# A change to a kernel

A Trainium2 kernel in raw Bass. Each change is traced through the code before it is run; then its result is given, and at the end why.

## The inputs

From the reference program:

~~~python
kernel_name = 'mk_flamingo_gated_d2_seqx_r4_5016f5'
~~~

The reference program's inputs, by name, type and shape:

~~~text
x: float32 [8, 256, 512]
ctx_2048: float32 [8, 256, 512]
g_xattn: float32 [2]
g_ffn: float32 [2]
L0_xattn_Wh: float32 [4, 128, 128]
L0_xattn_wg_w: float32 [512, 512]
L0_xattn_wo_w: float32 [512, 512]
L0_xattn_gn_gamma: float32 [512]
L0_xattn_gn_beta: float32 [512]
L0_ffn_W_up: float32 [512, 512]
L0_ffn_W_down: float32 [512, 512]
L0_ffn_W_gate: float32 [8, 512]
L0_ffn_W_expert: float32 [512, 512]
L1_ffn_w_gate: float32 [512, 64]
L1_ffn_w_shared_up: float32 [512, 256]
L1_ffn_w_shared_down: float32 [128, 512]
L1_ffn_w_up: float32 [64, 512, 128]
L1_ffn_w_down: float32 [64, 64, 512]
~~~

## The kernel

This version passes the check below. Parts that the changes do not touch are left out, as marked.

~~~python
from contextlib import ExitStack
import numpy as np
import concourse.bass as bass
from concourse import mybir
F32 = mybir.dt.float32
BF16 = mybir.dt.bfloat16
U32 = mybir.dt.uint32
ALU = mybir.AluOpType
ACT = mybir.ActivationFunctionType
AX = mybir.AxisListType
P = 128
NB, S, D = 8, 256, 512
T = S // P
NT = NB * T
KC = D // P
# ... lines 16 to 21 left out
E1, HE, TOPK, CAP = 64, 64, 6, 256
HT = CAP // P
HC = 2 * HT
# ... lines 25 to 29 left out
PAIRS = E1 // 2
# ... lines 31 to 38 left out
def build(nc, io, out):
# ... lines 40 to 42 left out
    xs_d = dram("xs_d", (E1 * CAP, D))
# ... lines 44 to 46 left out
    with ExitStack() as outer:
        def sem(name):
            return outer.enter_context(nc.semaphore(name))
        def sb(name, shape, dt=F32, ctx=outer):
            return ctx.enter_context(nc.sbuf_tensor(name, shape, dt))
# ... lines 52 to 65 left out
        with ExitStack() as mid:
# ... lines 67 to 83 left out
            drams = dict(xnT_d=xnT_d, v_d=v_d, xs_d=xs_d, y_d=y_d, acc_d=acc_d,
                         ids_d=ids_d, w_in=[sem(f"w_in{u}") for u in range(4)],
                         gate_in=sem("gate_in"), wo_in=sem("wo_in"), ffn_in=sem("ffn_in"), route_in=sem("route_in"))
# ... lines 87 to 89 left out
def since(eng, s, n):
    if n > 0:
        eng.wait_ge(s, n)
def pair_weights(v):
    flat = [v[n][:, :, :].rearrange("p k d -> p (k d)") for n in ("wo", "wupT", "wdnT", "wexp")]
    size = 2 * KC * 2 * HE
    return [f[:, 0:size].rearrange("p (e k n) -> p e k n", e=2, k=KC) for f in flat], [f[:, size:size + D] for f in flat]
def load_pair(eng, io, wu, wd, w_in, p):
    u = p % len(wu)
    eng.dma_start(wu[u], io["wu"][p, :, :].rearrange("p (e k n) -> p e k n", e=2, k=KC)).then_inc(w_in[u], 16)
    eng.dma_start(wd[u], io["wd"][p, :, :]).then_inc(w_in[u], 16)
# ... lines 101 to 105 left out
def setup_and_scores(nc, io, outer, v):
    ident, ident16, ones32, ones16, before16 = (v[n] for n in "ident ident16 ones32 ones16 before16".split())
    mhalf, iota_e, tok_f, tg_x, tg_f, AT = (v[n] for n in "mhalf iota_e tok_f tg_x tg_f AT".split())
    xnT_d, v_d, ids_d = (v[n] for n in "xnT_d v_d ids_d".split())
    with ExitStack() as ctx:
        sem = lambda n: outer.enter_context(nc.semaphore(n))
        sb = lambda n, s, d=F32: ctx.enter_context(nc.sbuf_tensor(n, s, d))
        ps = lambda n, s, d=F32: ctx.enter_context(nc.psum_tensor(n, s, d))
# ... lines 114 to 130 left out
        pX = ps("a_pX", [P, KC * S])
        pY = ps("a_pY", [P, KC * S])
        pS = [ps(f"a_pS{k}", [P, 512]) for k in range(3)]
        gates_in, wh_in, mask_in = sem("gates_in"), sem("wh_in"), sem("mask_in")
        ids_zeroed, pool_c, zero_set, tg_done = sem("ids_zeroed"), sem("pool_c"), sem("zero_set"), sem("tg_done")
        gram_mm, gram_ok = sem("gram_mm"), sem("gram_ok")
        x_in = [sem(f"ax_in{u}") for u in range(2)]
        cT_in = [sem(f"acT_in{u}") for u in range(2)]
        x_free, cT_free = sem("ax_free"), sem("acT_free")
        chain, var_ok, rstd_ok, xn_ok = sem("a_chain"), sem("a_var"), sem("a_rstd_s"), sem("a_xn_s")
        xT_mm, xT_ok, q_mm, q_ok, v_mm, v_ok, s_mm = (sem("a_" + n) for n in "xT_mm xT_ok q_mm q_ok v_mm v_ok s_mm".split())
        stored = [sem(f"a_stored{u}") for u in range(2)]
        sc_chain, at_done, passed = sem("a_sc_chain"), sem("a_at_done"), sem("a_passed")
        block = ctx.enter_context(nc.Block())
        @block.sync
        def _(sp):
# ... lines 147 to 177 left out
            last = NB // 2 - 1
            for u in range(2):
                store(last, 2 * last + u, u)
# ... lines 181 to 211 left out
        def _(act):
# ... lines 213 to 217 left out
            nc.scalar.activation(gram[:, :, :], pX[:, 0:H0 * P].rearrange("p (h e) -> p h e", h=H0), ACT.Copy).then_inc(gram_ok, 1)
            A = nc.scalar.activation
            def turned(i, u, c):
                if not (isinstance(i, int) and 2 * i + c < 2):
                    act.wait_ge(stored[u], (i + c // 2) * 32)
                act.wait_ge(xT_mm, at(i, c, 3))
                A(xnT[u][:, :, :], pX[:, :].rearrange("p (k s) -> p k s", k=KC), ACT.Copy).then_inc(xT_ok, 1)
            def valued(i, u):
                act.wait_ge(v_mm, at(i, u))
                A(val[u][:, :, :], pY[:, :].rearrange("p (t d) -> p t d", t=T), ACT.Copy).then_inc(v_ok, 1)
            def queried(i, u):
                act.wait_ge(q_mm, at(i, u))
                A(qT[:, :, :], pX[:, :].rearrange("p (k s) -> p k s", k=KC), ACT.Copy).then_inc(q_ok, 1)
            turned(0, 0, 0)
            with act.Fori(0, NB // 2 - 1) as i:
                for u in range(2):
                    queried(i, u)
                    valued(i, u)
                    turned(i, 1 - u, u + 1)
            queried(NB // 2 - 1, 0)
            valued(NB // 2 - 1, 0)
            turned(NB // 2 - 1, 1, 1)
# ... lines 240 to 242 left out
        def _(dve):
# ... lines 244 to 250 left out
            with dve.Fori(0, NB // 2) as i:
                for u in range(2):
# ... lines 253 to 255 left out
                    for t in range(T):
                        last = nc.vector.bn_stats(st[:, t, :], xin[u][:, t, :])
                    link(last, chain, base)
                    for t in range(T):
                        last = nc.vector.bn_aggr(mv[:, t, :], st[:, t, :])
                    link(last, chain, base)
# ... lines 262 to 264 left out
                    for t in range(T):
                        last = nc.vector.tensor_scalar(xn[u][:, t, :], xin[u][:, t, :], mv[:, t, 0:1], rstd[:, t:t + 1], ALU.subtract, ALU.mult)
                    link(last, chain, base)
# ... lines 268 to 273 left out
            for j in range(2):
                nc.vector.tensor_tensor(AT[:, 0, 2 * j:2 * j + 2, :], pS[j][:, :].rearrange("p (h s) -> p h s", h=2),
                                        mask[:, 0, 2 * j:2 * j + 2, :], ALU.mult).then_inc(sc_chain, 1)
            nc.vector.tensor_tensor(AT[:, 1, :, P:S], pS[2][:, :].rearrange("p (h s) -> p h s", h=H0),
                                    mask[:, 1, :, P:S], ALU.mult).then_inc(sc_chain, 1)
            computed = [lambda t: t[:, 0, :, :], lambda t: t[:, 1, :, P:S]]
            for j, part in enumerate(computed):
                dve.wait_ge(sc_chain, 2 + j)
                nc.vector.scalar_tensor_tensor(out=part(mask), in0=part(AT), scalar=-1.0, in1=part(AT), op0=ALU.mult, op1=ALU.max).then_inc(at_done, 1)
# ... lines 283 to 287 left out
        def _(pe):
            mm = nc.tensor.matmul
# ... lines 290 to 292 left out
            for h in range(H0):
                last = mm(pX[:, h * P:(h + 1) * P], whT[:, h, :], whT[:, h, :], start=True, stop=True)
            last.then_inc(gram_mm, 1)
            pe.wait_ge(zero_set, 1)
            for k in range(3):
                mm(pS[k][:, :], zeros[:, 0:P], zeros[:, :], start=True, stop=False, skip_group_check=True)
            pe.wait_ge(pool_c, 8)
            pe.wait_ge(gram_ok, 1)
            def turn(i, u, c):
                pe.wait_ge(xn_ok, at(i, c))
                for t in range(T):
                    for k in range(KC):
                        last = nc.tensor.transpose(pX[:, k * S + t * P:k * S + (t + 1) * P], xn[u][:, t, k * P:(k + 1) * P], ident[:, :])
                last.then_inc(xT_mm, 1)
            def values(i, u):
                pe.wait_ge(cT_in[u], i * 16 + 16)
                pe.wait_ge(v_ok, at(i, u))
                for t in range(T):
                    for h in range(H0):
                        last = mm(pY[:, t * D + h * P:t * D + (h + 1) * P], cT[u][:, h, t * P:(t + 1) * P], wh[:, h, :], start=True, stop=True)
                last.then_inc(v_mm, 1)
            def queries(i, u):
                pe.wait_ge(xT_ok, at(i, u))
                for h in range(H0):
                    last = mm(pX[:, h * S:(h + 1) * S], gram[:, h, :], xnT[u][:, h, :], start=True, stop=True)
                last.then_inc(q_mm, 1)
            def scores(i, u):
                for h in range(H0):
                    mm(pS[h // 2][:, (h % 2) * S:(h % 2 + 1) * S], cT[u][:, h, 0:P], qT[:, h, :], start=False, stop=False, skip_group_check=True)
                    last = mm(pS[2][:, h * P:(h + 1) * P], cT[u][:, h, P:S], qT[:, h, P:S], start=False, stop=False, skip_group_check=True)
                last.then_inc(cT_free, 1)
# ... lines 324 to 341 left out
            for k in range(3):
                last = mm(pS[k][:, :], zeros[:, 0:P], zeros[:, :], start=False, stop=True, skip_group_check=True)
            last.then_inc(s_mm, 1)
ORDER = [(u.split("+")[0], int(u.split("+")[1])) for u in """
F.out0+0 T.sum1a+2 T.Q7+2 F.stats+0 F.out1+0 T.V4+2 T.sum1b+2 T.S0+1 T.V5+2 F.norm+0 R.up+3 T.cT+1 T.S1+1 R.shared+3
# ... lines 347 to 352 left out
""".split()]
NW = 3
NP = 4
RELEASES = {
# ... lines 357 to 362 left out
    "R.turnA": ("x4T_ok", 2, 1), "R.turnB": ("x4T_ok", 2, 2), "R.gates": ("eg_ok", 1, 1), "R.up": ("shT_ok", 1, 1),
# ... lines 364 to 366 left out
def schedule():
    last = max(lag for _, lag in ORDER)
    return [(name, s - lag) for s in range(NB + last) for name, lag in ORDER if 0 <= s - lag < NB]
# ... lines 370 to 389 left out
def main_loop(nc, io, outer, v):
    with ExitStack() as ctx:
        sem = lambda n: outer.enter_context(nc.semaphore(n))
        sb = lambda n, s, d=F32: ctx.enter_context(nc.sbuf_tensor(n, s, d))
        ps = lambda n, s, d=F32: ctx.enter_context(nc.psum_tensor(n, s, d))
        ident, ident16, ones32, ones16, before16 = (v[n] for n in "ident ident16 ones32 ones16 before16".split())
        mhalf, iota_e, tok_f, tg_x, tg_f, AT = (v[n] for n in "mhalf iota_e tok_f tg_x tg_f AT".split())
        wg, wo, wupT, wdnT, wexp, wg0, wg1, wsu, wsd = (v[n] for n in "wg wo wupT wdnT wexp wg0 wg1 wsu wsd".split())
        gamma, beta, comb_all, iota_k, zero, addr, tokk = (v[n] for n in "gamma beta comb_all iota_k zero addr tokk".split())
        xnT_d, v_d, xs_d, y_d, acc_d, ids_d, w_in = (v[n] for n in "xnT_d v_d xs_d y_d acc_d ids_d w_in".split())
# ... lines 400 to 408 left out
        hT = sb("f_hT", [P, KC, S])
# ... lines 410 to 447 left out
        quad = ps("quad", [P, G, D])
        work = [ps(f"work{k}", [P, D]) for k in range(NW)]
        pV = ps("t_pV", [P, D])
# ... lines 451 to 454 left out
        for name in (
                "o_mm", "nT_mm", "gate_mm", "x1_mm", "x2T_mm", "lg_mm", "up_mm", "ex_mm", "dn_mm",
# ... lines 457 to 465 left out
            W[name] = sem("b_" + name)
        block = ctx.enter_context(nc.Block())
        @block.sync
        def _(sp):
# ... lines 470 to 473 left out
            def f_keys(b):
                since(sp, W["st_mm"], 8 * (b - 1))
                sp.dma_start(key[b % 2][:, :, :], io["ctx"][b, :, :].rearrange("(t p) d -> p t d", p=P)).then_inc(W[f"key_in{b % 2}"], 16)
            def t_values(b):
                since(sp, W["pv_mm"], 8 * b)
# ... lines 479 to 483 left out
            def first_pairs():
                for n in ("x1_mm", "up_mm", "ex_mm", "dn_mm"):
                    sp.wait_ge(W[n], 2 * NB)
                wu, wd = pair_weights(v)
                for p in range(len(wu)):
                    load_pair(sp, io, wu, wd, w_in, p)
# ... lines 490 to 499 left out
        def _(pool):
# ... lines 501 to 511 left out
            def sum_up(g, n):
                s = KC * g + n
                def stage(b):
                    pool.wait_ge(W["exp_ok"], 8 * b + s + 1)
                    if n == 1:
                        since(pool, W["z_mm"], 2 * b + g)
# ... lines 518 to 525 left out
            def add(g):
                def stage(b):
                    pool.wait_ge(W["att_ok"], 2 * b + g + 1)
                    since(pool, W[f"accst{b % 2}"], 16 * (b // 2))
                    g_.tensor_tensor(acc[b % 2][:, g, :], xs[b % 2][:, g, :], att[:, :], ALU.add).then_inc(W["x3_ok"], 1)
                return stage
            def send_rows(n):
                def stage(b):
                    if n == 0:
                        pool.wait_ge(W["route_ok"], b + 1)
                        if b == 0:
                            pool.wait_ge(W["xs_zero"], 16 * PAIRS)
                    per = T * TOPK // 4
                    for j in range(n * per, (n + 1) * per):
                        t, k = j // TOPK, j % TOPK
                        g_.indirect_dma_start(out=xs_d, out_offset=bass.IndirectOffsetOnAxis(ap=xaddr[b % 2][:, t, k:k + 1], axis=0),
                                              in_=normR[b % 2][:, t, :], in_offset=None, bounds_check=E1 * CAP - 1,
# ... lines 543 to 567 left out
        def _(act):
            A = nc.scalar.activation
            act.preload_act_table(ACT.Exp)
            def f_affine(half):
                def stage(b):
# ... lines 573 to 576 left out
                    for j in range(2):
                        k = 2 * half + j
                        done = A(hT[:, k, :], p[:, j, :], ACT.Identity, bias=beta[:, k:k + 1], scale=gamma[:, k:k + 1])
                    done.then_inc(W["yT_ok"], 1)
                return stage
            def f_turn2(half):
                def stage(b):
                    act.wait_ge(W["x2T_mm"], 2 * b + half + 1)
                    A(normT[:, 2 * half:2 * half + 2, :], halves(bank(f"F.turn2{'AB'[half]}", b)), ACT.Copy).then_inc(W["x2T_ok"], 1)
                return stage
            def f_best(b):
                act.wait_ge(W["gap_ok"], b + 1)
                A(egap[:, :, :], gap[:, :, :], ACT.Exp).then_inc(W["egap_ok"], 1)
            def f_up(half):
                def stage(b):
                    act.wait_ge(W["up_mm"], 2 * b + half + 1)
                    A(hT[:, 2 * half:2 * half + 2, :], halves(bank(f"F.up{'AB'[half]}", b)), ACT.Relu).then_inc(W["uT_ok"], 1)
                return stage
            def rows_of(g):
                def stage(b):
                    act.wait_ge(W["mT_mm"], 2 * b + g + 1)
                    A(mrow[g][:, :], bank(f"T.M{g}", b)[:, :].bitcast(BF16)[:, 0:D], ACT.Copy).then_inc(W["mrow_ok"], 1)
                return stage
            def exps(s):
                g, n = s // KC, s % KC
                def stage(b):
                    e = 8 * b + s
                    since(act, W["pv_mm"], e - NP + 1)
                    before = 2 * b + g - 1
                    since(act, W["sum_ok"], 3 * before + (1, 1, 2, 3)[n])
                    act.wait_ge(W["st_mm"], e + 1)
                    A(probs[s % NP][:, :, :], quad[:, :, :], ACT.Exp, scale=SCALE1).then_inc(W["exp_ok"], 1)
                return stage
            def keep(g):
                def stage(b):
                    act.wait_ge(W["pv_mm"], 8 * b + 4 * g + 4)
                    since(act, W["x3_ok"], 2 * b + g)
                    A(att[:, :], pV[:, :], ACT.Copy).then_inc(W["kept_ok"], 1)
                return stage
            def r_turn(half):
                def stage(b):
                    act.wait_ge(W["x4T_mm"], 2 * b + half + 1)
                    A(normRT[:, 2 * half:2 * half + 2, :], halves(bank(f"R.turn{'AB'[half]}", b)), ACT.Copy).then_inc(W["x4T_ok"], 1)
                return stage
            def r_gates(b):
                act.wait_ge(W["gt_mm"], b + 1)
                A(eg[:, :, :], bank("R.gates", b)[:, 0:T * E1].rearrange("p (t e) -> p t e", t=T), ACT.Exp, scale=-1.0).then_inc(W["eg_ok"], 1)
            def r_up(b):
                act.wait_ge(W["su_mm"], b + 1)
                A(es[:, :], bank("R.up", b)[:, S:2 * S], ACT.Exp, scale=-1.0).then_inc(W["es_ok"], 1)
# ... lines 627 to 630 left out
            fills = [(xs_d, p, "xs_zero") for p in range(PAIRS)] + [(y_d, p, "y_zero") for p in range(NB * S * TOPK // (P * HC))]
# ... lines 632 to 637 left out
            stages = {"F.turnA": f_affine(0), "F.turnB": f_affine(1), "F.turn2A": f_turn2(0), "F.turn2B": f_turn2(1), "F.best": f_best,
                      "F.upA": f_up(0), "F.upB": f_up(1), "T.M0": rows_of(0), "T.M1": rows_of(1), "T.V3": keep(0), "T.V7": keep(1),
                      "R.turnA": r_turn(0), "R.turnB": r_turn(1), "R.gates": r_gates, "R.up": r_up}
# ... lines 641 to 650 left out
        def _(dve):
# ... lines 652 to 669 left out
            def f_norm(b):
                dve.wait_ge(W["f_rstd_ok"], 3 * b + 1)
                for t in range(T):
                    V.tensor_scalar(norm[:, t, :], bank(f"F.out{t}", b)[:, :], mvF[:, t, 0:1], rstdF[:, t:t + 1],
                                    ALU.subtract, ALU.mult).then_inc(W["n_ok"], 1)
            def f_gate(half):
                def stage(b):
                    dve.wait_ge(W["yT_ok"], 2 * b + half + 1)
                    dve.wait_ge(W["gate_mm"], 2 * b + half + 1)
                    V.scalar_tensor_tensor(out=zT[:, 2 * half:2 * half + 2, :], in0=halves(bank(f"F.gate{'AB'[half]}", b)), scalar=0.0,
                                           in1=hT[:, 2 * half:2 * half + 2, :], op0=ALU.max, op1=ALU.mult).then_inc(W["zT_ok"], 1)
                return stage
            def f_res1(t):
                def stage(b):
# ... lines 684 to 686 left out
                    V.scalar_tensor_tensor(out=xs[b % 2][:, t, :], in0=bank(f"F.x1{'ab'[t]}", b)[:, :], scalar=tg_x[:, 0:1],
                                           in1=xin[:, t, :], op0=ALU.mult, op1=ALU.add).then_inc(W["x1_ok"], 1)
# ... lines 689 to 695 left out
            def f_norm2(b):
                dve.wait_ge(W["f_rstd_ok"], 3 * b + 2)
                for t in range(T):
                    ins = V.tensor_scalar(norm[:, t, :], xs[b % 2][:, t, :], mvF[:, t, 0:1], rstdF[:, t:t + 1], ALU.subtract, ALU.mult)
# ... lines 700 to 707 left out
            def f_weight(b):
                dve.wait_ge(W["egap_ok"], b + 1)
                e_ = egap[:, :, 0]
                link("f", V.tensor_scalar(rw[:, 0, :], e_, 1.0, None, ALU.add))
                link("f", V.reciprocal(rw[:, 1, :], rw[:, 0, :]))
                link("f", V.tensor_tensor(rw[:, 2, :], rw[:, 1, :], e_, ALU.mult))
                link("f", V.tensor_tensor(rw[:, 0, :], rw[:, 1, :], rw[:, 2, :], ALU.add))
                link("f", V.tensor_scalar(rw[:, 2, :], rw[:, 0, :], tg_f[:, 0:1], None, ALU.mult))
            def f_expert(t):
                def stage(b):
                    x = xs[b % 2]
                    dve.wait_ge(W["ex_mm"], 2 * b + t + 1)
                    V.scalar_tensor_tensor(out=x[:, t, :], in0=bank(f"F.expert{t}", b)[:, :], scalar=rw[:, 2, t:t + 1],
                                           in1=x[:, t, :], op0=ALU.mult, op1=ALU.add).then_inc(W["e_ok"], 1)
                return stage
            def f_down(t):
                def stage(b):
                    x = xs[b % 2]
                    dve.wait_ge(W["dn_mm"], 2 * b + t + 1)
                    dve.wait_ge(W["e_ok"], 2 * b + t + 1)
                    V.scalar_tensor_tensor(out=x[:, t, :], in0=bank(f"F.down{t}", b)[:, :], scalar=tg_f[:, 0:1], in1=x[:, t, :],
                                           op0=ALU.mult, op1=ALU.add).then_inc(W["x2_ok"], 1)
# ... lines 730 to 736 left out
            def f_norm3(b):
                dve.wait_ge(W["f_rstd_ok"], 3 * b + 3)
                for t in range(T):
                    ins = V.tensor_scalar(qry[b % 2][:, t, :], xs[b % 2][:, t, :], mvF[:, t, 0:1], rstdF[:, t:t + 1], ALU.subtract, ALU.mult)
                ins.then_inc(W["q_ok"], 1)
            def maxima(n):
                g, m = n // KC, n % KC
                def stage(b):
                    dve.wait_ge(W["s_mm"], 8 * b + n + 1)
                    if m == 0:
                        since(dve, W["nmp_ok"], 2 * b + g - 1)
                    V.tensor_reduce(nmx[g][:, m, :], quad[:, :, :], axis=AX.X, op=ALU.max, negate=True).then_inc(W["mx_ok"], 1)
                return stage
            def parts(g):
                def stage(b):
                    dve.wait_ge(W["mx_ok"], 8 * b + KC * (g + 1))
                    dve.wait_ge(W["zero_ok"], 1)
                    since(dve, W["mT_mm"], 2 * b + g)
# ... lines 755 to 760 left out
            def attended(g):
                def stage(b):
                    dve.wait_ge(W["z_mm"], 2 * b + g + 1)
                    blocks = rsum.rearrange("p (b r) -> p b r", r=HD)
                    since(dve, W["att_ok"], 2 * b + g)
# ... lines 766 to 770 left out
                    V.scalar_tensor_tensor(out=att[:, :], in0=att[:, :], scalar=tg_x[:, 1:2], in1=rsum,
                                           op0=ALU.mult, op1=ALU.mult).then_inc(W["att_ok"], 1)
# ... lines 773 to 779 left out
            def r_norm(b):
                dve.wait_ge(W["r_rstd_ok"], b + 1)
                since(dve, W[f"xscat{b % 2}"], 16 * T * TOPK * (b // 2))
                since(dve, W["x4T_mm"], 2 * b)
                for t in range(T):
                    ins = V.tensor_scalar(normR[b % 2][:, t, :], acc[b % 2][:, t, :], mvR[:, t, 0:1], rstdR[:, t:t + 1], ALU.subtract, ALU.mult)
                ins.then_inc(W["x4n_ok"], 1)
            def r_shared(b):
                p = bank("R.up", b)
# ... lines 789 to 791 left out
                link("r", V.tensor_tensor(es[:, :], p[:, S:2 * S], shT[:, :], ALU.mult))
                V.tensor_tensor(shT[:, :], p[:, 0:S], es[:, :], ALU.mult).then_inc(W["shT_ok"], 1)
            def r_down(t):
                def stage(b):
                    dve.wait_ge(W["sd_mm"], 2 * b + t + 1)
                    V.scalar_tensor_tensor(out=acc[b % 2][:, t, :], in0=bank(f"R.down{t}", b)[:, :], scalar=tg_f[:, 1:2],
                                           in1=acc[b % 2][:, t, :], op0=ALU.mult, op1=ALU.add).then_inc(W["acc_ok"], 1)
# ... lines 799 to 825 left out
            def r_slots(b):
# ... lines 827 to 829 left out
                for t in range(T):
                    ins = V.tensor_tensor(ohp[:, t, :, :], onehot[:, t, :, :],
                                          post[:, t, :].unsqueeze(1).broadcast_to([P, TOPK, E1]), ALU.mult)
                link("r", ins)
                link("r", V.tensor_reduce(pos[:, :, :], ohp[:, :, :, :], axis=AX.X, op=ALU.add))
            def r_places(b):
                fits, high, a_, b_, c_, d_, r_ = (small[:, k, :, :] for k in range(7))
                u = b % 2
                V.tensor_scalar(fits, pos[:, :, :], float(CAP), None, ALU.is_lt)
                V.tensor_scalar(high, pos[:, :, :], float(P), None, ALU.is_ge)
                V.scalar_tensor_tensor(out=r_, in0=topf[:, :, :], scalar=float(CAP), in1=pos[:, :, :], op0=ALU.mult, op1=ALU.add)
                link("r", V.tensor_scalar(a_, topf[:, :, :], 2.0, None, ALU.mult))
                link("r", V.scalar_tensor_tensor(out=c_, in0=pos[:, :, :], scalar=float(P), in1=a_, op0=ALU.mult, op1=ALU.add))
                V.scalar_tensor_tensor(out=d_, in0=high, scalar=-float(P * P - 1), in1=c_, op0=ALU.mult, op1=ALU.add)
                link("r", V.tensor_scalar(a_, fits, -SKIP, SKIP, ALU.mult, ALU.add))
                since(dve, W[f"xscat{u}"], 16 * T * TOPK * (b // 2))
                V.tensor_tensor(xaddr[u][:, :, :], r_, a_, ALU.add)
                since(dve, W[f"scat{u}"], 16 * T * TOPK * (b // 2))
                V.tensor_tensor(addr[u][:, :, :], d_, a_, ALU.add)
                link("r", V.tensor_tensor(b_, fits, top[:, :, 0:TOPK], ALU.mult))
# ... lines 850 to 853 left out
                for t in range(T):
                    V.tensor_scalar(comb_all[:, b * T + t, :], b_[:, t, :], wsum[:, 1, t:t + 1], tg_f[:, 1:2], ALU.mult, ALU.mult)
# ... lines 856 to 859 left out
            for t in range(T):
                stages[f"F.gate{'AB'[t]}"] = f_gate(t)
                stages[f"F.x1{'ab'[t]}"] = f_res1(t)
                stages[f"F.expert{t}"] = f_expert(t)
                stages[f"F.down{t}"] = f_down(t)
                stages[f"R.down{t}"] = r_down(t)
# ... lines 866 to 869 left out
        def _(pe):
            mm, tr = nc.tensor.matmul, nc.tensor.transpose
# ... lines 872 to 886 left out
            def by_rows(dst, lhs, w, t):
                for k in range(KC):
                    ins = mm(dst, lhs[:, k, t * P:(t + 1) * P], w[:, k, :], start=(k == 0), stop=(k == KC - 1))
                return ins
            def by_features(dst, w, rhs, half):
                for j in range(2):
                    o = 2 * half + j
                    for k in range(KC):
                        ins = mm(dst[:, j * S:(j + 1) * S], w[:, k, o * P:(o + 1) * P], rhs[:, k, :], start=(k == 0), stop=(k == KC - 1))
                return ins
            def f_out(s):
                def stage(b):
# ... lines 899 to 901 left out
                    for h in range(H0):
                        for t in range(T):
                            ins = mm(dst[:, h * P:(h + 1) * P], AT[:, t, h, s * P:(s + 1) * P],
# ... lines 905 to 912 left out
            def f_gate(half):
                def stage(b):
# ... lines 915 to 918 left out
                    by_features(open_bank(f"F.gate{'AB'[half]}", b), wg, xnT, half).then_inc(W["gate_mm"], 1)
# ... lines 920 to 940 left out
            def f_up(half):
                def stage(b):
                    pe.wait_ge(W["x2T_ok"], 2 * b + 2)
                    by_features(open_bank(f"F.up{'AB'[half]}", b), wupT, normT, half).then_inc(W["up_mm"], 1)
# ... lines 945 to 950 left out
            def f_down(t):
                def stage(b):
                    pe.wait_ge(W["uT_ok"], 2 * b + 2)
                    by_rows(open_bank(f"F.down{t}", b)[:, :], hT, wdnT, t).then_inc(W["dn_mm"], 1)
                return stage
            def scores(n):
                g, m = n // KC, n % KC
                def stage(b):
# ... lines 959 to 962 left out
                    for q in range(G):
                        r = slice(q * HD, (q + 1) * HD)
                        ins = mm(quad[:, q, :], qry[b % 2][r, g, m * P:(m + 1) * P], key[b % 2][r, g, :], start=True, stop=True)
# ... lines 966 to 975 left out
            def shifted(s):
                g, n = s // KC, s % KC
                def stage(b):
# ... lines 979 to 981 left out
                    for q in range(G):
                        r = slice(q * HD, (q + 1) * HD)
                        mm(quad[:, q, :], key[b % 2][r, g, n * P:(n + 1) * P], qry[b % 2][r, g, :], start=True, stop=False)
                    for q in range(G):
                        r = slice(q * HD, q * HD + 3)
                        ins = mm(quad[:, q, :], ones16[r, :], mrow[g][r, :], start=False, stop=True)
                    ins.then_inc(W["st_mm"], 1)
                return stage
            def weighted(s):
                g, n = s // KC, s % KC
                def stage(b):
                    pe.wait_ge(W["exp_ok"], 8 * b + s + 1)
                    if s == 0:
                        pe.wait_ge(W["cT_in"], 16 * (b + 1))
                    if n == 0:
                        since(pe, W["kept_ok"], 2 * b + g)
                    for q in range(G):
                        r = (g * G + q) * HD
                        ins = mm(pV[q * HD:(q + 1) * HD, :], cT[:, n, r:r + HD], probs[s % NP][:, q, :], start=(n == 0), stop=(n == KC - 1))
                    ins.then_inc(W["pv_mm"], 1)
                return stage
            def sums(g):
                def stage(b):
                    dst = open_bank(f"T.Z{g}", b)
                    pe.wait_ge(W["sum_ok"], 3 * (2 * b + g) + 3)
                    for q in range(G):
                        ins = mm(dst[q * HD:(q + 1) * HD, :], ones32[:, :], psum0[:, q, :], start=True, stop=True)
                    ins.then_inc(W["z_mm"], 1)
                return stage
            def r_turn(half):
                def stage(b):
                    pe.wait_ge(W["x4n_ok"], b + 1)
                    if b == 0:
                        pe.wait_ge(v["route_in"], 16 * 3)
                    transposes(open_bank(f"R.turn{'AB'[half]}", b), normR[b % 2], half).then_inc(W["x4T_mm"], 1)
                return stage
            def r_gates(b):
                pe.wait_ge(W["x4T_ok"], 2 * b + 2)
                dst = open_bank("R.gates", b)
                for t in range(T):
                    ins = by_rows(dst[:, t * E1:(t + 1) * E1], normRT, wg1, t)
                ins.then_inc(W["gt_mm"], 1)
            def r_up(b):
                pe.wait_ge(W["x4T_ok"], 2 * b + 2)
                by_features(open_bank("R.up", b), wsu, normRT, 0).then_inc(W["su_mm"], 1)
            def r_pos(b):
                pe.wait_ge(W["m_ok"], b + 1)
                dst = open_bank("R.pos", b)
                for t in range(T):
                    mm(dst[:, t * E1:(t + 1) * E1], before16[:, :], chosen16[:, t, :], start=True, stop=False)
                    ins = mm(dst[:, t * E1:(t + 1) * E1], ones16[:, :], cum16[:, t, :], start=False, stop=True)
                ins.then_inc(W["pos_mm"], 1)
            def r_down(t):
                def stage(b):
                    pe.wait_ge(W["shT_ok"], b + 1)
                    mm(open_bank(f"R.down{t}", b)[:, :], shT[:, t * P:(t + 1) * P], wsd[:, :], start=True, stop=True).then_inc(W["sd_mm"], 1)
                return stage
            stages = {"F.logits": f_logits, "T.M0": rows_of(0), "T.M1": rows_of(1), "T.Z0": sums(0), "T.Z1": sums(1),
                      "R.gates": r_gates, "R.up": r_up, "R.pos": r_pos}
            for t in range(T):
                c = "AB"[t]
                stages[f"F.out{t}"] = f_out(t)
                stages[f"F.turn{c}"] = f_turn(t)
                stages[f"F.gate{c}"] = f_gate(t)
                stages[f"F.x1{'ab'[t]}"] = f_x1(t)
                stages[f"F.turn2{c}"] = f_turn2(t)
                stages[f"F.up{c}"] = f_up(t)
                stages[f"F.expert{t}"] = f_expert(t)
                stages[f"F.down{t}"] = f_down(t)
                stages[f"R.turn{c}"] = r_turn(t)
                stages[f"R.down{t}"] = r_down(t)
            for n in range(KC * NG):
                stages[f"T.S{n}"] = scores(n)
                stages[f"T.Q{n}"] = shifted(n)
                stages[f"T.V{n}"] = weighted(n)
            steps(stages)
def experts(nc, io, out, outer, v):
    XB, OB = 4, 4
    HC = HT * 2
    HALF = TOPK // 2
    with ExitStack() as ctx:
        sem = lambda n: outer.enter_context(nc.semaphore(n))
        sb = lambda n, s, d=F32: ctx.enter_context(nc.sbuf_tensor(n, s, d))
        ps = lambda n, s, d=F32: ctx.enter_context(nc.psum_tensor(n, s, d))
        ident, comb_all, addr, tokk = v["ident"], v["comb_all"], v["addr"], v["tokk"]
        ids_d, xs_d, y_d, acc_d, w_in = v["ids_d"], v["xs_d"], v["y_d"], v["acc_d"], v["w_in"]
# ... lines 1068 to 1088 stand in the diff
        def uses(p, n):
            return p // n + 1
        @block.sync
        def _(sp):
            def load_rows(p):
                u = p % XB
                since(sp, T_mm, HC * (p - XB + 1))
                sp.dma_start(xg[u][:, :, :], xs_d[p * HC * P:(p + 1) * HC * P, :].rearrange("(n p) d -> p n d", p=P)).then_inc(x_in[u], 16)
            def load_weights(p):
                u = p % XB
                since(sp, up_mm, p - XB + 1)
                since(sp, dn_mm, HT * (p - XB + 1))
                load_pair(sp, io, wu, wd, w_in, p)
            def load_acc(n):
                per = NT // 4
                sp.dma_start(acc[:, n * per:(n + 1) * per, :], acc_d[n * per:(n + 1) * per, :, :].rearrange("i p d -> p i d")).then_inc(acc_in, 16)
            def load_part(j):
                u = j % (XB + OB)
                since(sp, part_ok, j - XB - OB + 1)
                i, h = j // 2, j % 2
                sp.dma_start(parts[u][:, 0:HALF, :], y_d[i * P * TOPK:(i + 1) * P * TOPK, :].rearrange("(p k) d -> p k d", k=TOPK)[:, h * HALF:(h + 1) * HALF, :]).then_inc(part_in[u], 16)
            for p in range(XB):
# ... lines 1111 to 1119 stand in the diff
            for u in range(OB):
                sp.wait_ge(y_sent[u], 16 * HC * (PAIRS // OB))
            for j in range(2 * NT):
                load_part(j)
        @block.gpsimd
        def _(pool):
            g_ = nc.gpsimd
            last = NB - 1
            for t in range(T):
                for k in range(TOPK):
                    g_.indirect_dma_start(out=ids_d, out_offset=bass.IndirectOffsetOnAxis(ap=addr[last % 2][:, t, k:k + 1], axis=0),
                                          in_=tokk[last % 2][:, t, k:k + 1], in_offset=None, bounds_check=P * P - 1,
                                          oob_is_err=False).then_inc(ids_sent, 16)
            pool.wait_ge(ids_in, 16)
            for p in range(PAIRS):
                u = p % OB
                for t in range(HT):
                    pool.wait_ge(oA_ok, HT * p + t + 1)
                    pool.wait_ge(oB_ok, HT * p + t + 1)
                    for e in range(2):
                        n = HT * e + t
                        g_.indirect_dma_start(out=y_d, out_offset=bass.IndirectOffsetOnAxis(ap=ids[:, HC * p + n:HC * p + n + 1], axis=0),
                                              in_=eo[u][:, n, :], in_offset=None, bounds_check=NB * S * TOPK - 1,
                                              oob_is_err=False).then_inc(y_sent[u], 16)
        @block.scalar
        def _(act):
            A = nc.scalar.activation
# ... lines 1147 to 1170 stand in the diff
            act.wait_ge(out_st, 16 * NT)
        @block.vector
        def _(dve):
# ... lines 1174 to 1198 stand in the diff
                u = j % (XB + OB)
                i, h = j // 2, j % 2
                dve.wait_ge(part_in[u], 16 * uses(j, XB + OB))
                if h:
                    dve.wait_ge(part_ok, j)
                for k in range(HALF):
                    ins = V.scalar_tensor_tensor(out=acc[:, i, :], in0=parts[u][:, k, :], scalar=comb_all[:, i, h * HALF + k:h * HALF + k + 1],
                                                 in1=acc[:, i, :], op0=ALU.mult, op1=ALU.add)
                    if k < HALF - 1:
                        ins.then_inc(tchain, 1)
                        links += 1
                        dve.wait_ge(tchain, links)
                    else:
                        ins.then_inc(part_ok, 1)
        @block.tensor
        def _(pe):
            mm, tr = nc.tensor.matmul, nc.tensor.transpose
            def transpose(p, e):
                u = p % XB
                if e == 0:
                    pe.wait_ge(x_in[u], 16 * uses(p, XB))
                for t in range(HT):
                    since(pe, (xA_ok, xB_ok)[t], 2 * p + e)
# ... lines 1222 to 1239 stand in the diff
                    pe.wait_ge(h_ok, p + 1)
                since(pe, oA_ok, HT * (p - 1) + t + 1)
                since(pe, oB_ok, HT * (p - 1) + t + 1)
                for e in range(2):
# ... lines 1244 to 1259 stand in the diff
    return np.ascontiguousarray(w.reshape(k, P, w.shape[1]).transpose(1, 0, 2))
def kernel(x, ctx_2048, g_xattn, g_ffn, L0_xattn_Wh, L0_xattn_wg_w, L0_xattn_wo_w, L0_xattn_gn_gamma,
           L0_xattn_gn_beta, L0_ffn_W_up, L0_ffn_W_down, L0_ffn_W_gate, L0_ffn_W_expert, L1_ffn_w_gate,
           L1_ffn_w_shared_up, L1_ffn_w_shared_down, L1_ffn_w_up, L1_ffn_w_down):
    import concourse.bacc as bacc
    from concourse.bass_utils import run_bass_kernel_spmd as run
    a = lambda t: np.asarray(t)
    c = np.ascontiguousarray
    wh = a(L0_xattn_Wh)
    arrays = {
        "x": c(a(x)),
        "ctx": c(a(ctx_2048)),
        "ctxT": c(a(ctx_2048).reshape(NB, S, KC, P).transpose(0, 3, 2, 1).reshape(NB, P, KC * S)),
        "gates": c(np.concatenate([np.tile(a(g_xattn)[None, :], (P, 1)), np.tile(a(g_ffn)[None, :], (P, 1))], axis=1)),
        "mask": decay_mask(),
        "wh": c(wh.transpose(1, 0, 2)),
        "whT": c(wh.transpose(2, 0, 1)),
        "wg": rows(a(L0_xattn_wg_w)),
        "wo": rows(a(L0_xattn_wo_w)),
        "wupT": rows(a(L0_ffn_W_up).T),
        "wdnT": rows(a(L0_ffn_W_down).T),
        "wexp": rows(a(L0_ffn_W_expert)),
        "wg0": rows(a(L0_ffn_W_gate).T),
        "wg1": rows(a(L1_ffn_w_gate)),
        "wsu": rows(a(L1_ffn_w_shared_up)),
        "wsd": c(a(L1_ffn_w_shared_down)),
        "gamma": c(a(L0_xattn_gn_gamma).reshape(KC, P).T),
        "beta": c(a(L0_xattn_gn_beta).reshape(KC, P).T),
        "wu": c(a(L1_ffn_w_up).reshape(PAIRS, 2, KC, P, 2 * HE).transpose(0, 3, 1, 2, 4).reshape(PAIRS, P, 2 * KC * 2 * HE)),
        "wd": c(a(L1_ffn_w_down).reshape(PAIRS, 2 * HE, D)),
    }
    nc = bacc.Bacc("TRN2", target_bir_lowering=False, num_devices=1)
    io = {n: nc.dram_tensor("in_" + n, t.shape, F32, kind="ExternalInput").ap() for n, t in arrays.items()}
    out = nc.dram_tensor("out", _SHAPE, F32, kind="ExternalOutput").ap()
    build(nc, io, out)
    r = run(nc, [{"in_" + n: t for n, t in arrays.items()}], core_ids=[0])
    return r.results[0]["out"]
~~~

## The check

Each version is built for the chip and then run in the instruction-level simulator with its race detector on. The run must end, and the outputs must be finite and agree with the reference within bounds. A version can fail by a data race, a semaphore race, a deadlock, NaN or inf, wrong values, a read of memory that it has not written, or a refusal by the build. The simulator fills memory that was never written with NaN and refuses most reads of bytes that still belong to an earlier tile.

## Change 1, to the kernel above

~~~diff
--- before.py
+++ after.py
@@ -1068,21 +1068,21 @@
         wu, wd = pair_weights(v)
         ids = sb("e_ids", [P, P], U32)
         xg = [sb(f"e_xg{u}", [P, HC, D]) for u in range(XB)]
-        xT = [sb(f"e_xT{u}", [P, 2, KC, CAP]) for u in range(2)]
+        xT = [sb(f"e_xT{u}", [P, 2, KC, CAP]) for u in range(3)]
         gate = sb("e_gate", [2 * HE, CAP])
         hT = [sb(f"e_hT{u}", [2 * HE, CAP]) for u in range(2)]
         eo = [sb(f"e_eo{u}", [P, HC, D]) for u in range(OB)]
         acc = sb("e_acc", [P, NT, D])
         parts = xg + eo
         pT = [ps(f"e_pT{t}", [P, KC * P]) for t in range(HT)]
-        pU = ps("e_pU", [P, 2 * CAP])
+        pU = [ps(f"e_pU{j}", [P, D]) for j in range(2)]
         pD = [ps(f"e_pD{k}", [P, D]) for k in range(HC)]
         ids_sent, ids_in, acc_in = sem("e_ids_sent"), sem("e_ids_in"), sem("e_acc_in")
         x_in = [sem(f"e_x_in{u}") for u in range(XB)]
         y_sent = [sem(f"e_y_sent{u}") for u in range(OB)]
         part_in = [sem(f"e_part_in{u}") for u in range(XB + OB)]
         out_st = sem("e_out_st")
-        T_mm, up_mm, dn_mm = (sem("e_" + n) for n in "T_mm up_mm dn_mm".split())
+        T_mm, gate_mm, up_mm, dn_mm = (sem("e_" + n) for n in "T_mm gate_mm up_mm dn_mm".split())
         xA_ok, xB_ok, gate_ok, h_ok, oA_ok, oB_ok, tchain, part_ok = (
             sem("e_" + n) for n in "xA_ok xB_ok gate_ok h_ok oA_ok oB_ok tchain part_ok".split())
         block = ctx.enter_context(nc.Block())
@@ -1111,9 +1111,12 @@
                 load_rows(p)
             sp.wait_ge(ids_sent, 16 * T * TOPK)
             sp.dma_start(ids[:, :], ids_d.rearrange("(p n) o -> p (n o)", p=P)).then_inc(ids_in, 16)
+            for p in range(XB, XB + 3):
+                load_rows(p)
             for p in range(XB, PAIRS):
-                load_rows(p)
                 load_weights(p)
+                if p + 3 < PAIRS:
+                    load_rows(p + 3)
                 if p % 6 == 5 and p // 6 < 4:
                     load_acc(p // 6)
             sp.wait_ge(T_mm, HC * PAIRS)
@@ -1147,24 +1150,29 @@
             act.preload_act_table(ACT.Silu)
             def turned(p, e):
                 act.wait_ge(T_mm, HC * p + HT * e + 1)
-                since(act, up_mm, p - 1)
-                A(xT[p % 2][:, e, :, 0:P], pT[0][:, :].rearrange("p (k s) -> p k s", k=KC), ACT.Copy).then_inc(xA_ok, 1)
+                since(act, up_mm, p - 2)
+                A(xT[p % 3][:, e, :, 0:P], pT[0][:, :].rearrange("p (k s) -> p k s", k=KC), ACT.Copy).then_inc(xA_ok, 1)
             def gated(p):
-                act.wait_ge(up_mm, p + 1)
-                A(gate[:, :], pU[:, 0:CAP], ACT.Silu).then_inc(gate_ok, 1)
+                act.wait_ge(gate_mm, p + 1)
+                since(act, h_ok, p)
+                A(gate[:, :], pU[0][:, 0:CAP], ACT.Silu).then_inc(gate_ok, 1)
             def evicted(p, t):
                 if t == 0 and p >= OB:
                     act.wait_ge(y_sent[p % OB], 16 * HC * (p // OB))
                 act.wait_ge(dn_mm, HT * p + t + 1)
                 A(eo[p % OB][:, t, :], pD[2 * t][:, :], ACT.Copy).then_inc(oA_ok, 1)
-            turned(0, 0)
-            turned(0, 1)
+            for p in range(2):
+                for e in range(2):
+                    turned(p, e)
             for p in range(PAIRS):
                 gated(p)
                 for t in range(HT):
-                    if p + 1 < PAIRS:
-                        turned(p + 1, t)
-                    evicted(p, t)
+                    if p + 2 < PAIRS:
+                        turned(p + 2, t)
+                    if p:
+                        evicted(p - 1, t)
+            for t in range(HT):
+                evicted(PAIRS - 1, t)
             for i in range(NT):
                 act.wait_ge(part_ok, 2 * i + 2)
                 act.dma_start(out.rearrange("b (t p) d -> (b t) p d", p=P)[i, :, :], acc[:, i, :]).then_inc(out_st, 16)
@@ -1174,25 +1182,31 @@
             V = nc.vector
             def turned(p, e):
                 dve.wait_ge(T_mm, HC * p + HT * e + 2)
-                since(dve, up_mm, p - 1)
-                V.tensor_copy(xT[p % 2][:, e, :, P:2 * P], pT[1][:, :].rearrange("p (k s) -> p k s", k=KC)).then_inc(xB_ok, 1)
+                since(dve, up_mm, p - 2)
+                V.tensor_copy(xT[p % 3][:, e, :, P:2 * P], pT[1][:, :].rearrange("p (k s) -> p k s", k=KC)).then_inc(xB_ok, 1)
             def hidden(p):
                 dve.wait_ge(gate_ok, p + 1)
+                dve.wait_ge(up_mm, p + 1)
                 since(dve, dn_mm, HT * (p - 1))
-                V.tensor_tensor(hT[p % 2][:, :], pU[:, CAP:2 * CAP], gate[:, :], ALU.mult).then_inc(h_ok, 1)
+                V.tensor_tensor(hT[p % 2][:, :], pU[1][:, 0:CAP], gate[:, :], ALU.mult).then_inc(h_ok, 1)
             def evicted(p, t):
                 if t == 0 and p >= OB:
                     dve.wait_ge(y_sent[p % OB], 16 * HC * (p // OB))
                 dve.wait_ge(dn_mm, HT * p + t + 1)
                 V.tensor_copy(eo[p % OB][:, HT + t, :], pD[2 * t + 1][:, :]).then_inc(oB_ok, 1)
-            turned(0, 0)
-            turned(0, 1)
+            for p in range(2):
+                for e in range(2):
+                    turned(p, e)
             for p in range(PAIRS):
-                hidden(p)
                 for t in range(HT):
-                    if p + 1 < PAIRS:
-                        turned(p + 1, t)
-                    evicted(p, t)
+                    if p + 2 < PAIRS:
+                        turned(p + 2, t)
+                    if p:
+                        evicted(p - 1, t)
+                    if t == 0:
+                        hidden(p)
+            for t in range(HT):
+                evicted(PAIRS - 1, t)
             dve.wait_ge(acc_in, 16 * 4)
             links = 0
             for j in range(2 * NT):
@@ -1222,18 +1236,20 @@
                     for k in range(KC):
                         last = tr(pT[t][:, k * P:(k + 1) * P], xg[u][:, HT * e + t, k * P:(k + 1) * P], ident[:, :])
                     last.then_inc(T_mm, 1)
-            def up(p):
+            def up(p, j):
                 u = p % XB
-                pe.wait_ge(w_in[u], 32 * uses(p, XB))
-                pe.wait_ge(xA_ok, 2 * p + 2)
-                pe.wait_ge(xB_ok, 2 * p + 2)
-                since(pe, h_ok, p)
-                for j in range(2):
-                    for k in range(KC):
-                        for e in range(2):
-                            last = mm(pU[HE * e:HE * (e + 1), j * CAP:(j + 1) * CAP], wu[u][:, e, k, j * HE:(j + 1) * HE],
-                                      xT[p % 2][:, e, k, :], start=(k == 0), stop=(k == KC - 1))
-                last.then_inc(up_mm, 1)
+                if j == 0:
+                    pe.wait_ge(w_in[u], 32 * uses(p, XB))
+                    pe.wait_ge(xA_ok, 2 * p + 2)
+                    pe.wait_ge(xB_ok, 2 * p + 2)
+                    since(pe, gate_ok, p)
+                else:
+                    since(pe, h_ok, p)
+                for k in range(KC):
+                    for e in range(2):
+                        last = mm(pU[j][HE * e:HE * (e + 1), 0:CAP], wu[u][:, e, k, j * HE:(j + 1) * HE],
+                                  xT[p % 3][:, e, k, :], start=(k == 0), stop=(k == KC - 1))
+                last.then_inc((gate_mm, up_mm)[j], 1)
             def down(p, t):
                 u = p % XB
                 if t == 0:
@@ -1244,16 +1260,18 @@
                     last = mm(pD[2 * t + e][:, :], hT[p % 2][HE * e:HE * (e + 1), t * P:(t + 1) * P], wd[u][HE * e:HE * (e + 1), :],
                               start=True, stop=True)
                 last.then_inc(dn_mm, 1)
-            transpose(0, 0)
-            transpose(0, 1)
-            up(0)
+            for p in range(2):
+                for e in range(2):
+                    transpose(p, e)
             for p in range(PAIRS):
                 for t in range(HT):
-                    if p + 1 < PAIRS:
-                        transpose(p + 1, t)
-                    down(p, t)
-                if p + 1 < PAIRS:
-                    up(p + 1)
+                    up(p, t)
+                    if p + 2 < PAIRS:
+                        transpose(p + 2, t)
+                    if p:
+                        down(p - 1, t)
+            for t in range(HT):
+                down(PAIRS - 1, t)
 _SHAPE = (NB, S, D)
 def rows(w):
     k = w.shape[0] // P
~~~

### Trace

1. The diff, hunk by hunk.
   - Allocations: `xT` goes from 2 to 3 slots. `pU` goes from one [128, 512] tensor to two. Semaphore `gate_mm` is new.
   - sync: rows 4..6 are loaded ahead; the loop then does `load_weights(p)` and `load_rows(p + 3)`.
   - scalar: `turned` uses `p % 3` and `up_mm >= p - 2`. `gated` waits on `gate_mm` and `h_ok` and reads `pU[0]`. Eviction lags by one pair and turning leads by two.
   - vector: the same `turned` change. `hidden` gains an `up_mm` wait, reads `pU[1]`, and moves after the t=0 eviction.
   - tensor: `up(p, j)` is split in two, and the loop interleaves up, transpose and down.

2. Space. PSUM: `pT` takes 2 banks, `pU` 2 x 2048 B = 2 banks, `pD` 4 banks, so 8 of 8. Could the enclosing scope hold a bank? `main_loop` runs in that scope with `quad` (4), `work` (3) and `pV` (1), already 8, so nothing else is held. SBUF: the stage holds ids 512, xg 32768, xT 24576, gate 1024, hT 2048, eo 32768, acc 32768 = 126464 B. The enclosing tiles are partly left out. Those whose shapes can be inferred (four 8192 B weights, wg 8192, wsu 4096, wsd 2048, AT 8192, small ones) add roughly 57 KB, plus an unseen `zero`. Against the roughly 208 KiB the Trainium skill gives as usable on the SBUF page, the 8192 B growth shows no overflow; an exact total cannot be formed.

3. `xT` reuse. `turned(3, e)` overwrites slot 0, last read by `up(0, 0)` and `up(0, 1)`. Does its wait cover both halves? `since(act, up_mm, 1)`: `up_mm` is incremented only on the last matmul of j=1, after j=0 in PE order, and the Trainium skill (TensorE page) says matmuls complete in program order. For p=31, slot 1, `up_mm >= 29` means pair 28 is done, and 28 % 3 = 1. The DVE line is identical. Reads: `up(p, 0)` waits `xA_ok` and `xB_ok >= 2p+2`; j=1 follows on the same queue.

4. `pU[0]`. PE writes it in `up(p, 0)` after `since(pe, gate_ok, p)`, so `gated(p-1)` has read it. ACT reads after `gate_mm >= p+1`. `pU[1]`: PE writes after `h_ok >= p`; DVE reads after the new `up_mm >= p+1`. Each tensor is one full 2 KiB bank, so PE writing `pU[1]` while ACT reads `pU[0]` touches different banks. The two e halves write partitions 0..63 and 64..127, hence different quadrants, so interleaved `start=(k == 0)` clears do not cross.

5. `gate` is a single buffer. Formerly ACT waited for `up_mm >= p+1`, which implied `h_ok >= p` through `up`. Now `gate_mm` no longer implies it: `up(p, 0)` waits only for `gate_ok`. Could `gated(1)` overwrite while `hidden(0)` reads? The added `since(act, h_ok, p)` demands `h_ok >= 1`, that is `hidden(0)` complete. Ordered.

6. `hT[p % 2]`: `hidden(2)` waits `dn_mm >= 2`, so `down(0, 0)` and `down(0, 1)` are done. `down(p, 0)` waits `h_ok >= p+1`. `pD`: `down(p, t)` waits for `oA_ok` and `oB_ok >= 2(p-1)+t+1`, exactly `evicted(p-1, t)`. Evictions still run in (p, t) order on both engines, so the counts keep their meaning for Pool's `HT * p + t + 1`. `eo` slot reuse keeps its `y_sent` wait, with p passed as the evicted pair.

7. `pT`: `transpose(p, e)` waits for `xA_ok`/`xB_ok >= 2p+e`. `turned` waits for `T_mm` at 4p+2e+1 or +2. PE emits transposes in (p, e, t) order: 0, 1, then 2 onward. `transpose(1, 0)` needs 2, met by the two copies of pair 0. Counts agree.

8. Deadlock, first trips. PE: T(0), T(1), then `up(0,0)` (xA, xB >= 2), T(2,0) needing 4, supplied by the preambles. `up(0,1)` has no h_ok wait at p=0. T(2,1) needs xA and xB >= 5. ACT does `gated(0)` (`gate_mm` 1), then `turned(2,0)` (`T_mm >= 9`, no up wait) giving 5. DVE does `turned(2,0)`, then `hidden(0)` needing gate_ok 1 and up_mm 1, both already issued. Then `turned(2,1)`.
   p=1: `up(1,0)` needs gate_ok 1. T(3,0) needs 6. `down(0,0)` needs h_ok 1. `up(1,1)` needs h_ok 1. T(3,1) needs xB 7 from DVE `turned(3,0)`, which needs `up_mm >= 1` and T_mm 14; both hold. DVE `evicted(0,0)` needs dn_mm 1, and `down(0,0)` precedes. `hidden(1)` needs up_mm 2; `up(1,1)` waits on nothing from `hidden(1)`.

9. Middle trip p=10. PE `up(10,0)` needs xA 22 (trip 8) and gate_ok 10 (trip 9). T(12,0) needs 24, from `turned(11,1)` in trip 9. `down(9,0)` needs h_ok 10, and oA 17 from `evicted(8,0)` in trip 9. `up(10,1)` needs h_ok 10. T(12,1) needs 25, from `turned(12,0)`, whose `up_mm >= 10` came in trip 9. ACT `gated(10)` needs h_ok 10, which DVE gave in trip 9. No cycle. Last: p=30 and 31 skip transposes on all three engines; `hidden(31)` runs in trip 31; the tail `down(31, t)` sees h_ok 32, and both engines evict pair 31, giving oA and oB 64.

10. sync. Rows 4..6 need T_mm 4, 8, 12; the last comes in PE trip 0, with rows 0..3 already loaded. `load_weights(4)` needs up_mm 1, dn_mm 2: end of PE trip 1, which uses only pair 3's rows. `load_rows(7)` needs T_mm 16, also trip 1. In general, weights p and rows p+3 need PE trip p-3, which uses rows up to p-1; these were issued earlier. Weights p are needed in trip p. `p + 3 < PAIRS` stops at p=28, loading row 31; all 32 are loaded once.
    Slot `xg[p % 4]` is rewritten only after pair p-4 is transposed, so one DMA per `x_in[u]` is outstanding. Weight slots wait for `up_mm` and `dn_mm`, and `up_mm` covers the gate half too.

11. Part loads into `xg + eo`. `sp.wait_ge(T_mm, HC * PAIRS)` = 128 and the `y_sent` waits of 512 stand. `load_acc` fires at 5, 11, 17, 23, four increments for `acc_in >= 64`. Pool's chain (`ids_in`, then oA/oB) depends on `ids_sent` from its own earlier scatters, sent before rows 4..6 are needed.

12. Operands: `tensor_tensor` has only one PSUM input (`pU[1][:, 0:CAP]`) and `gate` in SBUF, both [128, 256]. Matmul output has 256 columns in one bank. Names `e_pU0`, `e_pU1`, `e_gate_mm` collide with nothing printed.

13. Weighing. No unordered access, miscount or cycle appears. The riskiest new access is ACT overwriting the single `gate` early, closed by `since(act, h_ok, p)`; next is `xT` slot reuse, closed by `up_mm >= p - 2`. The residual doubt is SBUF space in unseen allocations. The forecast is that the version passes.

Verdict before the run: it passes the check (chance of passing: 92 in 100).

### Result

The version passed the check. It also gave the right result on a Trainium2 chip.

## Why change 1 passed

A near version failed with a data race:

~~~text
PsumBankConflict: PSUM bank conflict (core 0): Activation READ(e_pU) and the earlier PE WRITE(e_pU) both use PSUM bank 2, partitions 0-31, and nothing orders them: the earlier instruction is PE instruction #2447 and engine Activation is only synchronized with PE instructions through #2434.
Prior Instruction I-8786 :  PE Matmult out=[dt.float32@e_pU_set+256:[[512, 64], [1, 256]]] in=[dt.float32@e_xT0_set+512:[[2048, 128], [1, 256]], dt.float32@wo_set+320:[[2048, 128], [1, 64]]] start_tensor_calc=False stop_tensor_calc=False tile_size=(128, 64) tile_position=(0, 0) 
[cut]
~~~

From that version to this one:

~~~diff
--- before.py
+++ after.py
@@ -1076,5 +1076,5 @@
         parts = xg + eo
         pT = [ps(f"e_pT{t}", [P, KC * P]) for t in range(HT)]
-        pU = ps("e_pU", [P, 2 * CAP])
+        pU = [ps(f"e_pU{j}", [P, D]) for j in range(2)]
         pD = [ps(f"e_pD{k}", [P, D]) for k in range(HC)]
         ids_sent, ids_in, acc_in = sem("e_ids_sent"), sem("e_ids_in"), sem("e_acc_in")
@@ -1156,5 +1156,5 @@
                 act.wait_ge(gate_mm, p + 1)
                 since(act, h_ok, p)
-                A(gate[:, :], pU[:, 0:CAP], ACT.Silu).then_inc(gate_ok, 1)
+                A(gate[:, :], pU[0][:, 0:CAP], ACT.Silu).then_inc(gate_ok, 1)
             def evicted(p, t):
                 if t == 0 and p >= OB:
@@ -1189,5 +1189,5 @@
                 dve.wait_ge(up_mm, p + 1)
                 since(dve, dn_mm, HT * (p - 1))
-                V.tensor_tensor(hT[p % 2][:, :], pU[:, CAP:2 * CAP], gate[:, :], ALU.mult).then_inc(h_ok, 1)
+                V.tensor_tensor(hT[p % 2][:, :], pU[1][:, 0:CAP], gate[:, :], ALU.mult).then_inc(h_ok, 1)
             def evicted(p, t):
                 if t == 0 and p >= OB:
@@ -1248,5 +1248,5 @@
                 for k in range(KC):
                     for e in range(2):
-                        last = mm(pU[HE * e:HE * (e + 1), j * CAP:(j + 1) * CAP], wu[u][:, e, k, j * HE:(j + 1) * HE],
+                        last = mm(pU[j][HE * e:HE * (e + 1), 0:CAP], wu[u][:, e, k, j * HE:(j + 1) * HE],
                                   xT[p % 3][:, e, k, :], start=(k == 0), stop=(k == KC - 1))
                 last.then_inc((gate_mm, up_mm)[j], 1)
~~~

The change lets `gated(p)` start on `gate_mm >= p + 1`, before `up(p, 1)` has finished. ACT can then read the gate half while PE writes the up half. The line that keeps this sound is `pU = [ps(f"e_pU{j}", [P, D]) for j in range(2)]`. A [P, 512] fp32 tensor fills one 2 KiB bank, so the halves lie in separate banks.

The near version had the same split semaphores but kept `pU = ps("e_pU", [P, 2 * CAP])`, which is one bank. Its message names an ACT read of `e_pU` against PE #2447, writing `e_pU_set+256` from `e_xT0`: the j=1 half. ACT was synchronized only through #2434, likely the matmul that carries `gate_mm`. The columns are disjoint, yet the pair is refused.

The deciding rule is in the message and in the Trainium skill's PSUM page: two engines on one bank and 32-partition quadrant must be ordered, whatever the addresses.

The kernel before the change also had one bank. It was protected by `act.wait_ge(up_mm, p + 1)`, after both halves, and by `since(pe, h_ok, p)` before either was rewritten. Now `pU[0]` is guarded by `gate_mm` and `gate_ok`, and `pU[1]` by `up_mm` and `h_ok`.

The trace in hindsight. The forecast was right. Step 4 decided it: "PE writing `pU[1]` while ACT reads `pU[0]` touches different banks". Step 13 ranked the `gate` overwrite as riskiest, while the near run failed on the bank.

Step 5 is false in "`up(p, 0)` waits only for `gate_ok`". It also waits for `w_in`, `xA_ok >= 2p+2` and `xB_ok >= 2p+2`. Its conclusion stands: DVE's `turned(p, 1)` follows `hidden(p - 2)`, so `xB_ok` implies only `h_ok >= p - 1`, and `since(act, h_ok, p)` is needed.

Step 2 rested on left-out lines, for the enclosing SBUF tiles and the 4 banks given to `quad`. The pass settles its doubt about space.

To carry over. When one completion semaphore is split so that a reader of one half of a PSUM tensor starts before PE has written the other half, check that the halves lie in different banks or in different 32-partition quadrants, because disjoint columns of one bank and quadrant still conflict.
